# A change to a kernel

A Trainium2 kernel in Tile for eight cores. Each change is traced through the code before it is run; then its result is given, and at the end why.

## The inputs

From the reference program:

~~~python
kernel_name = 'mk_decoder_preln_d1_seqx_r4_754e92'
~~~

The reference program's inputs, by name, type and shape, before any split over the cores:

~~~text
x: bfloat16 [8, 512, 256]
ctx_1024: bfloat16 [8, 64, 256]
L0_attn_qkv_w: bfloat16 [768, 256]
L0_attn_qkv_b: bfloat16 [768]
L0_attn_proj_w: bfloat16 [256, 256]
L0_attn_proj_b: bfloat16 [256]
L0_ffn_w_router: bfloat16 [8, 256]
L0_ffn_w1_stack: bfloat16 [8, 256, 256]
L0_ffn_w2_stack: bfloat16 [8, 256, 256]
L0_ffn_ws1: bfloat16 [512, 256]
L0_ffn_ws2: bfloat16 [256, 512]
~~~

## The kernel

This version passes the check below. Lines that stand in the diff are not repeated here, as marked.

~~~python
import numpy as np
from concourse import bass, mybir
DT = mybir.dt
ACT = mybir.ActivationFunctionType
ALU = mybir.AluOpType
AX = mybir.AxisListType
CORES = ("core_a", "core_b", "hbm")
GROUPS = [list(range(8))]
def input_shard_spec():
    return {
        "x": (CORES, None, None),
        "ctx_1024": (CORES, None, None),
        "L0_ffn_w1_stack": (CORES, None, None),
        "L0_ffn_w2_stack": (CORES, None, None),
# ... lines 15 to 20 stand in the diff
    out = outs[0]
    EPS = 1e-5
    P = 128
# ... lines 24 to 64 stand in the diff
    nc.sync.dma_start(out=w2[:], in_=ins["L0_ffn_w2_stack"][0].rearrange("(m p) c -> p m c", p=P))
    ws1 = cpool.tile([P, P], bf, name="ws1")
# ... lines 67 to 183 stand in the diff
        return wall[:, e, 512 + ft * 256:512 + (ft + 1) * 256]
    def ws1T(k, ft):
# ... lines 186 to 282 stand in the diff
            r = wpool.tile([P, 4, P], bf, name="r")
            if wB is None:
                nc.vector.tensor_scalar(out=r[:], in0=ps[:], scalar1=0.0, scalar2=None, op0=ALU.max)
# ... lines 286 to 333 stand in the diff
~~~

## The check

Each version is built for the chip and then run in the instruction-level simulator with its race detector on. The run must end, and the outputs must be finite and agree with the reference within bounds. A version can fail by a data race, a semaphore race, a deadlock, NaN or inf, wrong values, a read of memory that it has not written, or a refusal by the build. The simulator fills memory that was never written with NaN and refuses most reads of bytes that still belong to an earlier tile. Tile gives a tile its slot at its first write; tiles of one tag take their slots in the order in which the code first writes them, while other ready work may be reordered; a deadlock over slots is found when the kernel is built.

## Change 1, to the kernel above

~~~diff
--- before.py
+++ after.py
@@ -15,6 +15,9 @@
         "L0_ffn_ws1": (("core_b", "hbm"), "core_a"),
         "L0_ffn_ws2": ("core_a", ("core_b", "hbm")),
     }
+class Job:
+    def __init__(self, gen, ready):
+        self.gen, self.ready, self.front = gen, ready, True
 def kernel(tc, ins, outs):
     nc = tc.nc
     bf, f32 = DT.bfloat16, DT.float32
@@ -24,41 +27,47 @@
     cpool = tc.alloc_tile_pool(name="const", bufs=1)
     wpool = tc.alloc_tile_pool(name="work", bufs=3)
     spool = tc.alloc_tile_pool(name="small", bufs=4)
-    epool = tc.alloc_tile_pool(name="epool", bufs=5)
+    epool = tc.alloc_tile_pool(name="epool", bufs=4)
     psc = tc.alloc_tile_pool(name="psc", bufs=2, space=bass.MemoryType.PSUM)
     pav = tc.alloc_tile_pool(name="pav", bufs=1, space=bass.MemoryType.PSUM)
     pup = tc.alloc_tile_pool(name="pup", bufs=1, space=bass.MemoryType.PSUM)
     pdn = tc.alloc_tile_pool(name="pdn", bufs=1, space=bass.MemoryType.PSUM)
     pms = tc.alloc_tile_pool(name="pms", bufs=1, space=bass.MemoryType.PSUM)
+    def sc(shape, dt, name):
+        return psc.tile(shape, dt, name=name, tag="sc")
+    def av_(shape, dt, name):
+        return pav.tile(shape, dt, name=name, tag="av")
+    def up_(shape, dt, name):
+        return pup.tile(shape, dt, name=name, tag="up")
+    def dn(shape, dt, name):
+        return pdn.tile(shape, dt, name=name, tag="dn")
+    def ms(shape, dt, name):
+        return pms.tile(shape, dt, name=name, tag="ms")
+    order = tc.manual_schedule(engines={mybir.EngineType.PE})
+    order.__enter__()
     x_sb = cpool.tile([P, 4, 256], bf, name="x_sb")
-    xin = ins["x"][0].rearrange("(t p) d -> p t d", p=P)
-    for t in range(4):
-        nc.sync.dma_start(out=x_sb[:, t, :], in_=xin[:, t, :])
-    wqkv = cpool.tile([P, 6, 256], bf, name="wqkv")
-    nc.scalar.dma_start(out=wqkv[:], in_=ins["L0_attn_qkv_w"].rearrange("(m p) c -> p m c", p=P))
-    m = np.zeros((P, 18), np.float32)
-    pp = np.arange(P) // 16
-    for par in range(2):
-        m[:, par] = pp % 2 == par
-    for j in range(8):
-        m[:, 2 + j] = pp == j
-        m[:, 10 + j] = np.arange(P) == 16 * (j ^ 1)
+    xin = ins["x"][0].rearrange("(p t) d -> p t d", t=4)
+    wqkv = cpool.tile([P, 3, 2, 256], bf, name="wqkv")
+    win = ins["L0_attn_qkv_w"].rearrange("(a p m) c -> p a m c", p=P, m=2)
+    nc.sync.dma_start(out=x_sb[:, 0:2], in_=xin[:, 0:2])
+    nc.scalar.dma_start(out=x_sb[:, 2:4], in_=xin[:, 2:4])
+    nc.sync.dma_start(out=wqkv[:, 1], in_=win[:, 1])
+    nc.scalar.dma_start(out=wqkv[:, 0], in_=win[:, 0])
+    bqr = cpool.tile([4, P], bf, name="bqr")
+    nc.sync.dma_start(out=bqr[:], in_=ins["L0_attn_qkv_b"][0:512].rearrange("(m p) -> m p", p=P))
+    m = np.zeros((P, 4), np.float32)
+    pp = np.arange(P)
+    m[:, 0] = (pp // 16) % 2 == 0
+    m[:, 1] = (pp // 16) % 2 == 1
+    m[:, 2] = pp % 32 == 16
+    m[:, 3] = pp % 32 == 0
     mask_d = nc.inline_tensor(m, name="head_masks")
-    mask = cpool.tile([P, 18], f32, name="mask")
-    nc.scalar.dma_start(out=mask[:], in_=mask_d[:, :])
-    bqk = cpool.tile([P, 4], bf, name="bqk")
+    mask = cpool.tile([P, 4], f32, name="mask")
+    nc.sync.dma_start(out=mask[:], in_=mask_d[:, :])
+    nc.scalar.dma_start(out=wqkv[:, 2], in_=win[:, 2])
     bvB = cpool.tile([P, 256], bf, name="bvB")
     bpB = cpool.tile([P, 256], bf, name="bpB")
-    with nc.allow_non_contiguous_dma("bias columns"):
-        nc.scalar.dma_start(out=bqk[:], in_=ins["L0_attn_qkv_b"][0:512].rearrange("(m p) -> p m", p=P))
-    nc.scalar.dma_start(out=bvB[:], in_=ins["L0_attn_qkv_b"][512:768].unsqueeze(0).broadcast_to([P, 256]))
-    nc.scalar.dma_start(out=bpB[:], in_=ins["L0_attn_proj_b"][:].unsqueeze(0).broadcast_to([P, 256]))
-    wp = cpool.tile([P, 2, 256], bf, name="wp")
-    nc.sync.dma_start(out=wp[:], in_=ins["L0_attn_proj_w"].rearrange("(m p) c -> p m c", p=P))
-    ctx = cpool.tile([64, 256], bf, name="ctx")
-    nc.sync.dma_start(out=ctx[:], in_=ins["ctx_1024"][0])
-    wr = cpool.tile([8, 256], bf, name="wr")
-    nc.sync.dma_start(out=wr[:], in_=ins["L0_ffn_w_router"][:, :])
+    nc.sync.dma_start(out=bvB[:], in_=ins["L0_attn_qkv_b"][512:768].unsqueeze(0).broadcast_to([P, 256]))
     w1 = cpool.tile([P, 2, 256], bf, name="w1")
     nc.sync.dma_start(out=w1[:], in_=ins["L0_ffn_w1_stack"][0].rearrange("(m p) c -> p m c", p=P))
     w2 = cpool.tile([P, 2, 256], bf, name="w2")
@@ -67,117 +76,157 @@
     nc.sync.dma_start(out=ws1[:], in_=ins["L0_ffn_ws1"][:, :])
     ws2 = cpool.tile([P, P], bf, name="ws2")
     nc.sync.dma_start(out=ws2[:], in_=ins["L0_ffn_ws2"][:, :])
+    wp = cpool.tile([P, 2, 256], bf, name="wp")
+    nc.sync.dma_start(out=wp[:], in_=ins["L0_attn_proj_w"].rearrange("(m p) c -> p m c", p=P))
+    nc.sync.dma_start(out=bpB[:], in_=ins["L0_attn_proj_b"][:].unsqueeze(0).broadcast_to([P, 256]))
+    ctx = cpool.tile([64, 256], bf, name="ctx")
+    nc.sync.dma_start(out=ctx[:], in_=ins["ctx_1024"][0])
+    wr = cpool.tile([8, 256], bf, name="wr")
+    nc.sync.dma_start(out=wr[:], in_=ins["L0_ffn_w_router"][:, :])
+    neghalf = cpool.tile([P, 4], f32, name="neghalf")
+    nc.gpsimd.memset(neghalf[:], -0.5)
+    warm = cpool.tile([P, 1], f32, name="warm")
+    nc.scalar.activation(out=warm[:], in_=neghalf[:, 0:1], func=ACT.Exp)
     ident = cpool.tile([P, P], bf, name="ident")
     nc.gpsimd.memset(ident[:], 0.0)
     nc.gpsimd.affine_select(out=ident[:], in_=ident[:], compare_op=ALU.not_equal, fill=1.0,
                             base=0, pattern=[[-1, P]], channel_multiplier=1)
-    neghalf = cpool.tile([P, 4], f32, name="neghalf")
-    nc.gpsimd.memset(neghalf[:], -0.5)
-    bias = cpool.tile([P, 3, 2], f32, name="bias")
-    for par in range(2):
-        nc.gpsimd.tensor_scalar(out=bias[:, par, :], in0=bqk[:, 0:2], scalar1=mask[:, par:par + 1],
-                                scalar2=None, op0=ALU.mult)
-    nc.gpsimd.tensor_copy(out=bias[:, 2, :], in_=bqk[:, 2:4])
-    xb = cpool.tile([P, 4, 256], f32, name="xb")
-    wT = cpool.tile([P, 2, 768], bf, name="wT")
-    wpT = cpool.tile([P, 2, 256], bf, name="wpT")
+    km = [cpool.tile([P, 2, 512], bf, name=f"km{j}") for j in range(8)]
+    for j in range(5):
+        nc.vector.memset(km[j][:], 0.0)
+    for j in range(5, 8):
+        nc.gpsimd.memset(km[j][:], 0.0)
+    vaug = cpool.tile([P, 4, 16, 17], bf, name="vaug")
+    nc.gpsimd.memset(vaug[:, :, :, 16:17], 1.0)
     def tp(ps, src):
         nc.tensor.transpose(ps, src, ident[:src.shape[0], :src.shape[0]])
-    pw = psc.tile([P, 2, 4, P], bf, name="pw", tag="sc")
-    for k in range(2):
-        for mm in range(4):
-            tp(pw[:, k, mm, :], wqkv[:, mm, k * P:(k + 1) * P])
-    nc.scalar.copy(wT[:, :, 0:512], pw[:].rearrange("p k m f -> p k (m f)"))
-    pw2 = psc.tile([P, 2, 2, 2, P], bf, name="pw2", tag="sc")
-    for k in range(2):
-        for mm in range(2):
-            tp(pw2[:, 0, k, mm, :], wqkv[:, 4 + mm, k * P:(k + 1) * P])
-            tp(pw2[:, 1, k, mm, :], wp[:, mm, k * P:(k + 1) * P])
-    nc.scalar.copy(wT[:, :, 512:768], pw2[:, 0].rearrange("p k m f -> p k (m f)"))
-    nc.scalar.copy(wpT[:], pw2[:, 1].rearrange("p k m f -> p k (m f)"))
-    def norm_stats(src, rstd, mv):
+    def stats(src, mv):
         st = spool.tile([P, 6], f32, name="st")
         nc.vector.bn_stats(out=st[:], in_=src)
         nc.vector.bn_aggr(out=mv, in_=st[:])
     mv1 = cpool.tile([P, 4, 2], f32, name="mv1")
     rs1 = cpool.tile([P, 4], f32, name="rs1")
+    ve1 = cpool.tile([P, 4], f32, name="ve1")
     xh = cpool.tile([P, 4, 256], bf, name="xh")
-    xhT = cpool.tile([P, 2, 512], bf, name="xhT")
-    for t in range(4):
-        norm_stats(x_sb[:, t, :], None, mv1[:, t, :])
-    ve = cpool.tile([P, 4], f32, name="ve")
-    nc.vector.tensor_scalar(out=ve[:], in0=mv1[:, :, 1], scalar1=EPS, scalar2=None, op0=ALU.add)
-    nc.gpsimd.tensor_tensor(out=rs1[:], in0=ve[:], in1=neghalf[:], op=ALU.pow)
+    xhT = cpool.tile([P, 2, 4, P], bf, name="xhT")
+    for hf in range(2):
+        for t in (2 * hf, 2 * hf + 1):
+            stats(x_sb[:, t, :], mv1[:, t, :])
+        s_ = slice(2 * hf, 2 * hf + 2)
+        nc.vector.tensor_scalar(out=ve1[:, s_], in0=mv1[:, s_, 1], scalar1=EPS, scalar2=None, op0=ALU.add)
+        nc.gpsimd.tensor_tensor(out=rs1[:, s_], in0=ve1[:, s_], in1=neghalf[:, s_], op=ALU.pow)
     for t in range(4):
         nc.vector.tensor_scalar(out=xh[:, t, :], in0=x_sb[:, t, :], scalar1=mv1[:, t, 0:1],
                                 scalar2=rs1[:, t:t + 1], op0=ALU.subtract, op1=ALU.mult)
-    px = psc.tile([P, 2, 4, P], bf, name="px", tag="sc")
-    for t in range(4):
-        for k in range(2):
-            tp(px[:, k, t, :], xh[:, t, k * P:(k + 1) * P])
+    wT = cpool.tile([P, 2, 768], bf, name="wT")
+    wpT = cpool.tile([P, 2, 256], bf, name="wpT")
+    bias = cpool.tile([P, 2, 4], f32, name="bias")
+    bqk = cpool.tile([P, 4], f32, name="bqk")
+    for a, pool in ((1, up_), (0, dn)):
+        pw = pool([P, 2, 2, P], bf, "pw")
+        for k in range(2):
+            for mm in range(2):
+                tp(pw[:, k, mm, :], wqkv[:, a, mm, k * P:(k + 1) * P])
+        nc.scalar.copy(wT[:, :, a * 256:(a + 1) * 256].rearrange("q k (p m) -> q k m p", m=2), pw[:])
+    pq = av_([P, 4], bf, "pq")
+    tp(pq[:], bqr[:])
+    nc.vector.tensor_copy(out=bqk[:], in_=pq[:])
+    for par in range(2):
+        nc.gpsimd.tensor_scalar(out=bias[:, par, :], in0=bqk[:], scalar1=mask[:, par:par + 1],
+                                scalar2=None, op0=ALU.mult)
+        nc.gpsimd.tensor_scalar(out=bias[:, par, 2:4], in0=bias[:, par, 2:4],
+                                scalar1=mask[:, 2 + par:3 + par], scalar2=None, op0=ALU.add)
+    for hf in range(2):
+        px = sc([P, 2, 2, P], bf, "px")
+        for i in range(2):
+            for k in range(2):
+                tp(px[:, k, i, :], xh[:, 2 * hf + i, k * P:(k + 1) * P])
+        dst = xhT[:, :, 2 * hf:2 * hf + 2, :]
+        if hf == 0:
+            nc.vector.tensor_copy(out=dst, in_=px[:])
+        else:
+            nc.scalar.copy(dst, px[:])
+    qm = [cpool.tile([P, 2, 512], bf, name=f"qm{par}") for par in range(2)]
+    kp = [cpool.tile([P, 2, 512], bf, name=f"kp{par}") for par in range(2)]
+    def qk_proj(mt, a):
+        ps = (up_ if a else dn)([P, 512], f32, "psqk")
+        for k in range(2):
+            nc.tensor.matmul(ps[:], lhsT=wT[:, k, a * 256 + mt * P:a * 256 + (mt + 1) * P],
+                             rhs=xhT[:, k].rearrange("q t p -> q (t p)"), start=k == 0, stop=k == 1)
+        dst = kp if a else qm
+        bi = bias[:, :, a * 2 + mt:a * 2 + mt + 1]
+        for par in range(2) if a else (1, 0):
+            if par == 0 if a else par == 1:
+                nc.scalar.activation(out=dst[par][:, mt, :], in_=ps[:], func=ACT.Identity,
+                                     bias=bi[:, par], scale=mask[:, par:par + 1])
+            else:
+                nc.vector.tensor_scalar(out=dst[par][:, mt, :], in0=ps[:], scalar1=mask[:, par:par + 1],
+                                        scalar2=bi[:, par], op0=ALU.mult, op1=ALU.add)
+    def k_heads(mt):
+        for g in range(4):
+            r = slice(32 * g, 32 * g + 32)
+            for par in range(2):
+                nc.vector.tensor_copy(out=km[2 * g + par][r, mt, :], in_=kp[par][r, mt, :])
+    qk_proj(0, 1)
+    qk_proj(0, 0)
+    k_heads(0)
+    pv = ms([P, 2, 2, P], bf, "pv")
     for k in range(2):
-        nc.vector.tensor_copy(out=xhT[:, k, :], in_=px[:, k].rearrange("p t f -> p (t f)"))
-    qm = [cpool.tile([P, 2, 512], bf, name=f"qm{par}") for par in range(2)]
-    kT = cpool.tile([P, 2, 512], bf, name="kT")
-    km = [cpool.tile([P, 2, 512], bf, name=f"km{j}") for j in range(8)]
-    vaug = cpool.tile([P, 4, 16, 17], bf, name="vaug")
-    nc.gpsimd.memset(vaug[:, :, :, 16:17], 1.0)
-    for mt in range(2):
-        for a in (1, 0):
-            ps = psc.tile([P, 512], f32, name="psqk", tag="sc")
+        for mm in range(2):
+            tp(pv[:, k, mm, :], wqkv[:, 2, mm, k * P:(k + 1) * P])
+    nc.scalar.copy(wT[:, :, 512:768].rearrange("q k (p m) -> q k m p", m=2), pv[:])
+    for tt in range(2):
+        ps = (ms if tt else av_)([P, 2, 256], f32, "psv")
+        for i in range(2):
             for k in range(2):
-                nc.tensor.matmul(ps[:], lhsT=wT[:, k, a * 256 + mt * P:a * 256 + (mt + 1) * P],
-                                 rhs=xhT[:, k, :], start=k == 0, stop=k == 1)
-            if a == 1:
-                nc.scalar.activation(out=kT[:, mt, :], in_=ps[:], func=ACT.Identity, bias=bias[:, 2, mt:mt + 1])
-                for j in range(8):
-                    nc.vector.tensor_scalar(out=km[j][:, mt, :], in0=kT[:, mt, :], scalar1=mask[:, 2 + j:3 + j],
-                                            scalar2=mask[:, 10 + j:11 + j], op0=ALU.mult, op1=ALU.add)
-            else:
-                nc.scalar.activation(out=qm[0][:, mt, :], in_=ps[:], func=ACT.Identity,
-                                     bias=bias[:, 0, mt:mt + 1], scale=mask[:, 0:1])
-                nc.scalar.activation(out=qm[1][:, mt, :], in_=ps[:], func=ACT.Identity,
-                                     bias=bias[:, 1, mt:mt + 1], scale=mask[:, 1:2])
-        if mt == 0:
-            for tt in range(2):
-                ps = psc.tile([P, 2, 256], f32, name="psv", tag="sc")
-                for i in range(2):
-                    t = 2 * tt + i
-                    for k in range(2):
-                        nc.tensor.matmul(ps[:, i, :], lhsT=xhT[:, k, t * P:(t + 1) * P],
-                                         rhs=wT[:, k, 512:768], start=k == 0, stop=k == 1)
-                for i in range(2):
-                    nc.vector.tensor_tensor(out=vaug[:, 2 * tt + i, :, 0:16],
-                                            in0=ps[:, i].rearrange("p (h e) -> p h e", e=16),
-                                            in1=bvB[:].rearrange("p (h e) -> p h e", e=16), op=ALU.add)
-    for t in range(4):
-        nc.gpsimd.tensor_tensor(out=xb[:, t, :], in0=x_sb[:, t, :], in1=bpB[:], op=ALU.add)
-    ctxT = cpool.tile([P, 2, 64], bf, name="ctxT")
-    wrT = cpool.tile([P, 2, 8], bf, name="wrT")
-    pc = pms.tile([P, 2, 72], bf, name="pc", tag="ms")
-    for k in range(2):
-        tp(pc[:, k, 0:64], ctx[:, k * P:(k + 1) * P])
-        tp(pc[:, k, 64:72], wr[:, k * P:(k + 1) * P])
-    nc.vector.tensor_scalar(out=ctxT[:], in0=pc[:, :, 0:64], scalar1=1.0 / 16, scalar2=None, op0=ALU.mult)
-    nc.vector.tensor_copy(out=wrT[:], in_=pc[:, :, 64:72])
+                nc.tensor.matmul(ps[:, i, :], lhsT=xhT[:, k, 2 * tt + i, :], rhs=wT[:, k, 512:768],
+                                 start=k == 0, stop=k == 1)
+        for i in range(2):
+            nc.vector.tensor_tensor(out=vaug[:, 2 * tt + i, :, 0:16],
+                                    in0=ps[:, i].rearrange("p (h e) -> p h e", e=16),
+                                    in1=bvB[:].rearrange("p (h e) -> p h e", e=16), op=ALU.add)
+    qk_proj(1, 1)
+    qk_proj(1, 0)
+    k_heads(1)
     mine = cpool.tile([P, 10, P], bf, name="mine")
-    pa = pup.tile([P, 8, P], bf, name="pa", tag="up")
-    for mm in range(2):
-        for k in range(2):
-            tp(pa[:, k * 2 + mm, :], w1[:, mm, k * P:(k + 1) * P])
-            tp(pa[:, 4 + k * 2 + mm, :], w2[:, mm, k * P:(k + 1) * P])
-    pb = pdn.tile([P, 2, P], bf, name="pb", tag="dn")
-    tp(pb[:, 0, :], ws1[:])
-    tp(pb[:, 1, :], ws2[:])
-    nc.vector.tensor_copy(out=mine[:, 0:8, :], in_=pa[:])
-    nc.vector.tensor_copy(out=mine[:, 8:10, :], in_=pb[:])
     wall = cpool.tile([P, 8, 1280], bf, name="wall")
     every = [cpool.tile([P, 8, 256], bf, name=f"every{b}") for b in range(4)]
     coll = tc.collective(replica_groups=GROUPS, shared_outs=[wall[:]] + [t[:] for t in every], sems=5)
     cc = coll.__enter__()
-    inc = cc.remote_dma_broadcast_einops(wall[:], mine[:].rearrange("p a b -> p (a b)"),
-                                         remote_sem=cc.sems[4], repeat="R p f -> S p R f")
-    cc.wait_inc(cc.sems[4], inc, acquire=[wall[:]])
+    xb = cpool.tile([P, 4, 256], f32, name="xb")
+    ctxT = cpool.tile([P, 2, 64], bf, name="ctxT")
+    wrT = cpool.tile([P, 2, 8], bf, name="wrT")
+    def prep():
+        pa = up_([P, 8, P], bf, "pa")
+        for mm in range(2):
+            for k in range(2):
+                tp(pa[:, k * 2 + mm, :], w1[:, mm, k * P:(k + 1) * P])
+                tp(pa[:, 4 + k * 2 + mm, :], w2[:, mm, k * P:(k + 1) * P])
+        nc.vector.tensor_copy(out=mine[:, 0:8, :], in_=pa[:])
+        yield 0.6, 0.0
+        pb = dn([P, 2, P], bf, "pb")
+        tp(pb[:, 0, :], ws1[:])
+        tp(pb[:, 1, :], ws2[:])
+        nc.vector.tensor_copy(out=mine[:, 8:10, :], in_=pb[:])
+        inc = cc.remote_dma_broadcast_einops(wall[:], mine[:].rearrange("p a b -> p (a b)"),
+                                             remote_sem=cc.sems[4], repeat="R p f -> S p R f")
+        cc.wait_inc(cc.sems[4], inc, acquire=[wall[:]])
+        yield 0.15, 0.0
+        pc = ms([P, 2, 72], bf, "pc")
+        for k in range(2):
+            tp(pc[:, k, 0:64], ctx[:, k * P:(k + 1) * P])
+            tp(pc[:, k, 64:72], wr[:, k * P:(k + 1) * P])
+        nc.vector.tensor_scalar(out=ctxT[:], in0=pc[:, :, 0:64], scalar1=1.0 / 16, scalar2=None, op0=ALU.mult)
+        nc.vector.tensor_copy(out=wrT[:], in_=pc[:, :, 64:72])
+        yield 0.2, 1.0
+        pw2 = ms([P, 2, 2, P], bf, "pw2")
+        for k in range(2):
+            for mm in range(2):
+                tp(pw2[:, k, mm, :], wp[:, mm, k * P:(k + 1) * P])
+        nc.vector.tensor_copy(out=wpT[:].rearrange("q k (m p) -> q k m p", m=2), in_=pw2[:])
+        for t in range(4):
+            nc.gpsimd.tensor_tensor(out=xb[:, t, :], in0=x_sb[:, t, :], in1=bpB[:], op=ALU.add)
+        yield 0.3, 0.0
     def w1T(e, k, ft):
         return wall[:, e, (k * 2 + ft) * P:(k * 2 + ft + 1) * P]
     def w2T(e, ft):
@@ -186,97 +235,95 @@
         return wall[:, 4 * k + ft, 1024:1152]
     def ws2T(ft, ch):
         return wall[:, 4 * ch + ft, 1152:1280]
-    def attention(b):
-        av = pav.tile([P, 16, 17], f32, name="av", tag="av")
-        for mt in range(2):
-            for jp in range(4):
-                ps = psc.tile([P, 2, 4, P], f32, name="ps", tag="sc")
-                for par in range(2):
-                    for kt in range(4):
-                        nc.tensor.matmul(ps[:, par, kt, :], lhsT=km[2 * jp + par][:, mt, kt * P:(kt + 1) * P],
-                                         rhs=qm[par][:, mt, b * P:(b + 1) * P], start=True, stop=True)
-                e = epool.tile([P, 2, 4, P], bf, name="e")
-                nc.scalar.activation(out=e[:], in_=ps[:], func=ACT.Exp, scale=0.25)
-                for par in range(2):
-                    h = 8 * mt + 2 * jp + par
-                    for kt in range(4):
-                        nc.tensor.matmul(av[:, h, :], lhsT=e[:, par, kt, :], rhs=vaug[:, kt, h, :],
-                                         start=kt == 0, stop=kt == 3)
+    chunks = [(b, mt, g) for b in range(4) for mt in range(2) for g in range(4)]
+    es, avs = {}, {}
+    def scores(i):
+        b, mt, g = chunks[i]
+        ps = sc([P, 2, 4, P], f32, "ps")
+        for par in range(2):
+            for kt in range(4):
+                nc.tensor.matmul(ps[:, par, kt, :], lhsT=km[2 * g + par][:, mt, kt * P:(kt + 1) * P],
+                                 rhs=qm[par][:, mt, b * P:(b + 1) * P], start=True, stop=True)
+        es[i] = epool.tile([P, 2, 4, P], bf, name="e")
+        nc.scalar.activation(out=es[i][:], in_=ps[:], func=ACT.Exp, scale=0.25)
+    def values(i):
+        b, mt, g = chunks[i]
+        if b not in avs:
+            avs[b] = av_([P, 16, 17], f32, "av")
+        av, e = avs[b], es.pop(i)
+        for par in range(2):
+            h = 8 * mt + 2 * g + par
+            for kt in range(4):
+                nc.tensor.matmul(av[:, h, :], lhsT=e[:, par, kt, :], rhs=vaug[:, kt, h, :],
+                                 start=kt == 0, stop=kt == 3)
+    def normalize(b):
+        av = avs.pop(b)
         rc = spool.tile([P, 16, 1], f32, name="rc")
         nc.vector.reciprocal(out=rc[:], in_=av[:, :, 16:17])
         o = wpool.tile([P, 16, 16], bf, name="o")
         nc.vector.tensor_tensor(out=o[:], in0=av[:, :, 0:16], in1=rc[:].broadcast_to([P, 16, 16]), op=ALU.mult)
         return o
-    def transpose2(src, name, on_act=False):
-        ps = pms.tile([P, 2, P], bf, name="pst", tag="ms")
+    tail = [False]
+    def transpose2(src, name):
+        ps = ms([P, 2, P], bf, "pst")
         for k in range(2):
             tp(ps[:, k, :], src[:, k * P:(k + 1) * P])
         dst = wpool.tile([P, 2, P], bf, name=name)
-        if on_act:
-            nc.scalar.copy(dst[:], ps[:])
-        else:
-            nc.vector.tensor_copy(out=dst[:], in_=ps[:])
+        nc.vector.tensor_copy(out=dst[:], in_=ps[:])
         return dst
-    def layer_norm(src, name):
+    def centered(src, name):
         mv = spool.tile([P, 2], f32, name="mv")
-        norm_stats(src, None, mv[:])
-        v = spool.tile([P, 1], f32, name="v")
+        stats(src, mv[:])
+        h = wpool.tile([P, 256], bf, name=name)
+        nc.vector.tensor_scalar(out=h[:], in0=src, scalar1=mv[:, 0:1], scalar2=None, op0=ALU.subtract)
+        v = spool.tile([P, 1], f32, name="v" + name)
         nc.vector.tensor_scalar(out=v[:], in0=mv[:, 1:2], scalar1=EPS, scalar2=None, op0=ALU.add)
-        rs = spool.tile([P, 1], f32, name="rs")
+        rs = spool.tile([P, 1], f32, name="rs" + name)
         nc.gpsimd.tensor_tensor(out=rs[:], in0=v[:], in1=neghalf[:, 0:1], op=ALU.pow)
-        h = wpool.tile([P, 256], bf, name=name)
-        nc.vector.tensor_scalar(out=h[:], in0=src, scalar1=mv[:, 0:1], scalar2=rs[:],
-                                op0=ALU.subtract, op1=ALU.mult)
-        return h
-    def post(b, o):
+        return h, v, rs
+    def post(b, o, job):
         oT = transpose2(o[:].rearrange("p h e -> p (h e)"), "oT")
-        pj = pms.tile([P, 256], f32, name="pj", tag="ms")
+        yield 0.15, 0.7
+        pj = ms([P, 256], f32, "pj")
         for k in range(2):
             nc.tensor.matmul(pj[:], lhsT=oT[:, k, :], rhs=wpT[:, k, :], start=k == 0, stop=k == 1)
         x1 = wpool.tile([P, 256], f32, name="x1")
         nc.vector.tensor_tensor(out=x1[:], in0=pj[:], in1=xb[:, b, :], op=ALU.add)
-        h2 = layer_norm(x1[:], "h2")
+        h2, v2, rs2 = centered(x1[:], "h2")
+        yield 0.27, 1.5
         h2T = transpose2(h2[:], "h2T")
-        lg = pms.tile([P, 64], f32, name="lg", tag="ms")
+        yield 0.15, 0.7
+        lg = ms([P, 64], f32, "lg")
         for k in range(2):
             nc.tensor.matmul(lg[:], lhsT=h2T[:, k, :], rhs=ctxT[:, k, :], start=k == 0, stop=k == 1)
         nm = spool.tile([P, 1], f32, name="nm")
         nc.vector.tensor_reduce(out=nm[:], in_=lg[:], axis=AX.X, op=ALU.max, negate=True)
+        nmr = spool.tile([P, 1], f32, name="nmr")
+        nc.vector.tensor_tensor(out=nmr[:], in0=nm[:], in1=rs2[:], op=ALU.mult)
         pe = wpool.tile([P, 64], bf, name="pe")
         sm = spool.tile([P, 1], f32, name="sm")
-        nc.scalar.activation(out=pe[:], in_=lg[:], func=ACT.Exp, bias=nm[:], accum_out=sm[:])
+        nc.scalar.activation(out=pe[:], in_=lg[:], func=ACT.Exp, bias=nmr[:], scale=rs2[:], accum_out=sm[:])
         r2 = spool.tile([P, 1], f32, name="r2")
         nc.vector.reciprocal(out=r2[:], in_=sm[:])
-        pt = pms.tile([64, P], bf, name="pt", tag="ms")
+        yield 0.08, 1.3
+        pt = ms([64, P], bf, "pt")
         tp(pt[:], pe[:])
         peT = wpool.tile([64, P], bf, name="peT")
         nc.vector.tensor_copy(out=peT[:], in_=pt[:])
-        xo = pms.tile([P, 256], f32, name="xo", tag="ms")
+        yield 0.1, 0.6
+        xo = ms([P, 256], f32, "xo")
         nc.tensor.matmul(xo[:], lhsT=peT[:], rhs=ctx[:], start=True, stop=True)
         x2 = wpool.tile([P, 256], f32, name="x2")
         nc.vector.scalar_tensor_tensor(out=x2[:], in0=xo[:], scalar=r2[:], in1=x1[:], op0=ALU.mult, op1=ALU.add)
-        h3 = layer_norm(x2[:], "h3")
+        h3, v3, rs3 = centered(x2[:], "h3")
+        yield 0.15, 1.6
         h3T = transpose2(h3[:], "h3T")
-        rl = pms.tile([P, 8], f32, name="rl", tag="ms")
-        for k in range(2):
-            nc.tensor.matmul(rl[:], lhsT=h3T[:, k, :], rhs=wrT[:, k, :], start=k == 0, stop=k == 1)
-        m8 = spool.tile([P, 8], f32, name="m8")
-        nc.vector.max(out=m8[:], in_=rl[:])
-        nm8 = spool.tile([P, 1], f32, name="nm8")
-        nc.vector.tensor_scalar(out=nm8[:], in0=m8[:, 0:1], scalar1=-0.5, scalar2=None, op0=ALU.mult)
-        e8 = spool.tile([P, 8], f32, name="e8")
-        nc.scalar.activation(out=e8[:], in_=rl[:], func=ACT.Exp, scale=0.5, bias=nm8[:])
-        sw = spool.tile([P, 8], bf, name="sw")
-        nc.vector.scalar_tensor_tensor(out=sw[:], in0=rl[:], scalar=m8[:, 1:2], in1=e8[:],
-                                       op0=ALU.is_ge, op1=ALU.mult)
-        s2 = spool.tile([P, 8], f32, name="s2")
-        gs = spool.tile([P, 1], f32, name="gs")
-        nc.vector.scalar_tensor_tensor(out=s2[:], in0=sw[:], scalar=1.0, in1=sw[:],
-                                       op0=ALU.mult, op1=ALU.mult, accum_out=gs[:])
-        gr = spool.tile([P, 1], f32, name="gr")
-        nc.vector.reciprocal(out=gr[:], in_=gs[:])
-        def up(tiles, wB, i):
-            ps = (psc if last else pup).tile([P, 4, P], f32, name="psu", tag="sc" if last else "up")
+        iv = spool.tile([P, 1], f32, name="iv")
+        nc.vector.reciprocal(out=iv[:], in_=v3[:])
+        yield 0.15, 0.6
+        job.front = False
+        def up(tiles, wB, on_pool):
+            ps = (sc if tail[0] else up_)([P, 4, P], f32, "psu")
             for i, wf in enumerate(tiles):
                 for k in range(2):
                     nc.tensor.matmul(ps[:, i, :], lhsT=wf(k), rhs=h3T[:, k, :], start=k == 0, stop=k == 1)
@@ -286,48 +333,127 @@
             else:
                 nc.vector.scalar_tensor_tensor(out=r[:], in0=ps[:], scalar=0.0, in1=wB[:], op0=ALU.max, op1=ALU.mult)
             s = wpool.tile([P, 4, P], bf, name="s")
-            if last:
+            if tail[0]:
                 nc.scalar.activation(out=s[:], in_=r[:], func=ACT.Square)
+            elif on_pool:
+                nc.gpsimd.tensor_tensor(out=s[:], in0=r[:], in1=r[:], op=ALU.mult)
             else:
-                nc.gpsimd.tensor_tensor(out=s[:], in0=r[:], in1=r[:], op=ALU.mult)
+                nc.vector.tensor_tensor(out=s[:], in0=r[:], in1=r[:], op=ALU.mult)
             return s
-        last = b == 3
-        s = up([lambda k, ft=ft: ws1T(k, ft) for ft in range(4)], None, 0)
-        pd = pdn.tile([P, 2, 256], f32, name="pd", tag="dn")
-        for ch in range(2):
-            for ft in range(4):
-                nc.tensor.matmul(pd[:, 0, ch * P:(ch + 1) * P], lhsT=s[:, ft, :], rhs=ws2T(ft, ch),
-                                 start=ft == 0, stop=ft == 3)
-        acc = wpool.tile([P, 256], f32, name="acc")
-        nc.vector.tensor_tensor(out=acc[:], in0=pd[:, 0, :], in1=x2[:], op=ALU.add)
-        for eh in range(2):
-            wps = (psc if last else pup).tile([P, 4, P], f32, name="wps", tag="sc" if last else "up")
+        rl = ms([P, 8], f32, "rl")
+        for k in range(2):
+            nc.tensor.matmul(rl[:], lhsT=h3T[:, k, :], rhs=wrT[:, k, :], start=k == 0, stop=k == 1)
+        m8 = spool.tile([P, 8], f32, name="m8")
+        nc.vector.max(out=m8[:], in_=rl[:])
+        hr = spool.tile([P, 1], f32, name="hr")
+        nc.vector.tensor_scalar(out=hr[:], in0=rs3[:], scalar1=0.5, scalar2=None, op0=ALU.mult)
+        nm8 = spool.tile([P, 1], f32, name="nm8")
+        nc.vector.scalar_tensor_tensor(out=nm8[:], in0=m8[:, 0:1], scalar=-1.0, in1=hr[:], op0=ALU.mult, op1=ALU.mult)
+        e8 = spool.tile([P, 8], f32, name="e8")
+        nc.scalar.activation(out=e8[:], in_=rl[:], func=ACT.Exp, scale=hr[:], bias=nm8[:])
+        sw = spool.tile([P, 8], bf, name="sw")
+        nc.vector.scalar_tensor_tensor(out=sw[:], in0=rl[:], scalar=m8[:, 1:2], in1=e8[:],
+                                       op0=ALU.is_ge, op1=ALU.mult)
+        s0 = up([lambda k, ft=ft: ws1T(k, ft) for ft in range(4)], None, True)
+        s2 = spool.tile([P, 8], f32, name="s2")
+        gs = spool.tile([P, 1], f32, name="gs")
+        nc.vector.scalar_tensor_tensor(out=s2[:], in0=sw[:], scalar=1.0, in1=sw[:],
+                                       op0=ALU.mult, op1=ALU.mult, accum_out=gs[:])
+        gr = spool.tile([P, 1], f32, name="gr")
+        nc.vector.reciprocal(out=gr[:], in_=gs[:])
+        gv = spool.tile([P, 1], f32, name="gv")
+        nc.vector.tensor_tensor(out=gv[:], in0=gr[:], in1=iv[:], op=ALU.mult)
+        yield 0.6, 0.9
+        pd = dn([P, 2, 256], f32, "pd")
+        def weights(eh):
+            wps = (sc if tail[0] else up_)([P, 4, P], f32, "wps")
             for i in range(4):
                 e = 4 * eh + i
                 nc.tensor.matmul(wps[:, i, :], lhsT=sw[:, e:e + 1].broadcast_to([P, P]), rhs=ident[:],
                                  start=True, stop=True)
             wB = wpool.tile([P, 4, P], bf, name="wB")
-            if last:
-                nc.scalar.copy(wB[:], wps[:])
-            else:
-                nc.vector.tensor_copy(out=wB[:], in_=wps[:])
-            for ft in range(2):
-                s = up([lambda k, e=4 * eh + i: w1T(e, k, ft) for i in range(4)], wB, 1)
-                for i in range(4):
-                    nc.tensor.matmul(pd[:, 1, :], lhsT=s[:, i, :], rhs=w2T(4 * eh + i, ft),
-                                     start=eh == 0 and ft == 0 and i == 0, stop=eh == 1 and ft == 1 and i == 3)
+            nc.scalar.copy(wB[:], wps[:])
+            return wB
+        def group(eh, ft, wB, on_pool):
+            return up([lambda k, e=4 * eh + i: w1T(e, k, ft) for i in range(4)], wB, on_pool)
+        def down(eh, ft, s):
+            for i in range(4):
+                nc.tensor.matmul(pd[:, 1, :], lhsT=s[:, i, :], rhs=w2T(4 * eh + i, ft),
+                                 start=eh == 0 and ft == 0 and i == 0, stop=eh == 1 and ft == 1 and i == 3)
+        wB = weights(0)
+        yield 0.27, 0.8
+        s1 = group(0, 0, wB, False)
+        yield 0.53, 0.0
+        for ch in range(2):
+            for ft in range(4):
+                nc.tensor.matmul(pd[:, 0, ch * P:(ch + 1) * P], lhsT=s0[:, ft, :], rhs=ws2T(ft, ch),
+                                 start=ft == 0, stop=ft == 3)
+        acc = wpool.tile([P, 256], f32, name="acc")
+        nc.vector.scalar_tensor_tensor(out=acc[:], in0=pd[:, 0, :], scalar=iv[:], in1=x2[:],
+                                       op0=ALU.mult, op1=ALU.add)
+        yield 0.53, 0.3
+        s2_ = group(0, 1, wB, True)
+        yield 0.53, 0.0
+        down(0, 0, s1)
+        yield 0.53, 0.3
+        wB = weights(1)
+        yield 0.27, 0.8
+        s3 = group(1, 0, wB, False)
+        yield 0.53, 0.0
+        down(0, 1, s2_)
+        yield 0.53, 0.3
+        s4 = group(1, 1, wB, False)
+        yield 0.53, 0.0
+        down(1, 0, s3)
+        yield 0.53, 0.6
+        down(1, 1, s4)
         ob = wpool.tile([P, 256], bf, name="ob")
-        nc.vector.scalar_tensor_tensor(out=ob[:], in0=pd[:, 1, :], scalar=gr[:], in1=acc[:], op0=ALU.mult, op1=ALU.add)
+        nc.vector.scalar_tensor_tensor(out=ob[:], in0=pd[:, 1, :], scalar=gv[:], in1=acc[:], op0=ALU.mult, op1=ALU.add)
         inc = cc.remote_dma_broadcast_einops(every[b][:], ob[:], remote_sem=cc.sems[b], repeat="R p f -> S p R f")
         cc.wait_inc(cc.sems[b], inc, acquire=[every[b][:]])
-        nc.sync.dma_start(out=out[:, b * P:(b + 1) * P, :].rearrange("r p d -> p r d"), in_=every[b][:])
-    prev = None
-    for b in range(4):
-        if prev is not None:
-            post(*prev)
-        o = attention(b)
-        prev = (b, o)
-    post(*prev)
+        nc.sync.dma_start(out=out.rearrange("r (p t) d -> t p r d", t=4)[b], in_=every[b][:])
+        yield 0.53, 0.0
+    jobs = [Job(prep(), 0.0)]
+    T = 0.0
+    ffn_from = 14.0
+    def run(T, budget):
+        used = 0.0
+        while used < budget:
+            backs = [j for j in jobs if not j.front][:1] if T >= ffn_from else []
+            due = [j for j in jobs if j.ready <= T + used and (j.front or j in backs)]
+            if not due:
+                break
+            j = min(due, key=lambda j: not j.front)
+            try:
+                c, d = next(j.gen)
+            except StopIteration:
+                jobs.remove(j)
+                continue
+            used += c
+            j.ready = T + used + d
+        return used
+    scores(0)
+    scores(1)
+    for i in range(32):
+        if i + 2 < 32:
+            scores(i + 2)
+        values(i)
+        used = run(T, 0.55)
+        T += max(0.95, 0.75 + used)
+        if i % 8 == 7:
+            b = i // 8
+            o = normalize(b)
+            j = Job(None, T + 0.8)
+            j.gen = post(b, o, j)
+            jobs.append(j)
+    tail[0] = True
+    while jobs:
+        used = run(T, 0.5)
+        if not used and jobs:
+            used = max(0.01, min(j.ready for j in jobs) - T)
+            T = max(T, ffn_from)
+        T += used
     coll.__exit__(None, None, None)
+    order.__exit__(None, None, None)
     for p in (pms, pdn, pup, pav, psc, epool, spool, wpool, cpool):
         p.release()
~~~

### Trace

1. Hunks in order.
   - `Job` class: host-side bookkeeping only.
   - Pools: `epool` goes from 5 to 4 bufs. Helpers use tags sc (2 bufs), av, up, dn, ms (1 each). A manual PE order is opened.
   - Loads: x becomes `(p t)`, qkv weights become `(a p m)`, bias rows go to `bqr`, the mask is [P,4].
   - Setup: `km` memsets, transposes through up/dn/av/sc/ms, `bias` [P,2,4], `kp`, `k_heads`.
   - `prep` generator: fills `mine`, broadcasts on sems[4], writes `ctxT`, `wrT`, `wpT`, `xb`.
   - Attention: split into `scores`, `values`, `normalize`.
   - `post`: a generator with `centered` and deferred rstd, using tags s, h3T, x2, sw, dn.
   - Driver: `run`, `jobs`, a tail; the out DMA is viewed as `t p r d`.

2. Token order. `xin` puts token 4p+t at x_sb[p,t]. Block b therefore holds tokens 4p+b, and `out.rearrange("r (p t) d -> t p r d", t=4)[b]` writes those same rows. Keys and `vaug` share one permutation, which the sum over keys ignores. Indices agree.

3. Weight order. wqkv[p,a,m] is row 256a+2p+m. The transpose puts it in pw[:,k,m,p], and the copy target `"q k (p m) -> q k m p"` places it at column 256a+2p+m. This gives natural order for a=0,1 and for v through `pv`. `wp` keeps `(m p)` on both sides.

4. Bias and masks. `bqr` [4,128] transposes to `pq` [128,4]; its count is even, so the paired 2-byte transpose writes fill whole words. Columns 0,1 are q and 2,3 are k. `bi = bias[:, :, a*2+mt:...]` selects the right one. Does the added 1 in `bias[:, par, 2:4]` disturb scores? For par 0 it lands on rows p%32==16, where qm[0] is zero by mask 0. For par 1 it lands on p%32==0, where qm[1] is zero. It contributes 0.
   `km[j]` is zeroed whole, then rows 32g..32g+31 are copied for both mt, so every byte is written before `scores`. Each copy starts in one quadrant.

5. PSUM space: sc is 2 x 4 KiB = 4 banks, and av, up, dn, ms are one each, 8 in all. The largest new tenants, `psv` and `psqk`, are 2 KiB and `pa` is 2 KiB, so each fits a bank. ScalarE and VectorE both read one `psqk` bank; the Trainium skill makes that a collision if simultaneous, and Tile orders same-bank pairs of engines within a tensor.

6. Accumulation bits. The Trainium skill's PSUM page says a first matmul clears the bits of the whole bank on the 32-partition quadrants it writes. In `pd`, both `pd[:, 0]` groups finish before `down(0,0,s1)` starts `pd[:, 1]`; its later parts use start false, and nothing else starts in that bank. In `av` each head finishes its four kt before the next head. Could another job start in dn midway? `backs = [...][:1]` lets only one job past its front, and `prep`'s `pb` is long finished. Closed.

7. Attention slots. At trip i, e(i), e(i+1), e(i+2) are live: 3 of 4. ps(i+2) reuses the slot of ps(i), freed by Exp(i), which precedes it in code. av(1) is first written at i=8, after `normalize(0)` at i=7. The last trips make no new scores. No cycle here.

8. Can the fixed PE order and the interleaved jobs exhaust a tag? The driver by hand:
   - `prep` runs at i=0 (0.6), i=1 (0.15 and 0.2) and i=3 (0.3). T is 4.45 after i=3 and 8.25 after i=7.
   - Job 0 steps at i=9, 10, 12, 13, 15, 16, 18. At i=19 (T=18.99) it sets `front = False` and makes s0.
   - Job 0 then does weights(0) near i=20, s1 at 21, pd0 at 22, s2_ at 23, down(0,0) at 24.
   - Job 1 makes its own s0 at i=25 while job 0 is still in its back part. Live s: s2_ and s0'.
   - Job 0: s3 at i=27 (3 live), down(0,1) at 28, s4 at 29 (3 live), down(1,0) at 30, down(1,1) at 31.

9. Tail. Job 0 ends at T=36.78; job 1 does weights(0). Job 2 makes s0'' near 37.85, so s0' and s0'' are live. Job 1's s1' makes 3; pd0 frees s0'; s2_' makes 3; down(0,0) frees s1'; s3' makes 3; and so on. Job 3 makes s0''' only near 46.3, when job 1 is over. The count never passes 3, equal to `wpool` bufs. Tile takes slots from a free pool, so the long-held s0'' does not block by rotation. A fourth live s would have had to wait for a slot, a deadlock if the fixed PE order put its reader before the last reads of the other three.

10. Other tags. h3T: job 0 last reads it in group(1,1) at i=29, and job 3 writes its own near 45.6, so at most jobs 1, 2, 3 hold it: 3 of 3. x2 lives from `xo` to `acc`; job 3's comes after job 1's acc. sw lives to weights(1), at most 3 of 4. x1, wB, r, o and acc are shorter. `iv` and `rs3` stay under 4. Every ms, up and sc tile is consumed within its own section, before a yield, so bufs=1 suffices.

11. Collective. `mine` is fully written in `prep` before the broadcast, and `wait_inc(cc.sems[4], ..., acquire=[wall[:]])` precedes all uses of wall, first at i=19. Jobs end in the order 0 to 3 on all cores, with one semaphore each. `coll` exits before `order`, properly nested.

12. Arithmetic. h2 and h3 now lack rstd. Logits: exp(rs2*lg + nm*rs2) is exact since rs2>0. Router: hr=0.5*rs3, nm8=-m8*hr, giving the former half-exponent; the top-2 test is unaffected by a positive scale. Squared ReLU lacks rs3², and `iv`=1/(var+eps) supplies it in acc and, through gv=gr*iv, in ob. bf16 is relative, so precision is similar; only a near-tied router choice could flip.

13. Operands. Scale and bias `[P,1]` f32 pointers are legal on ScalarE. GpSimd touches only SBUF (bias, s, xb, rs). VectorE has at most one PSUM tensor input everywhere: `rl` with e8, `pd` with iv and x2. `neghalf` is memset before `warm` and pow. `wT`'s three parts, `wpT`, `ctxT` and `wrT` are written before the posts begin at i=9.
    SBUF growth is small: `kp` adds 4 KiB, while kT and one e buffer go.

14. Weighing: no fault was met. The riskiest access is s0'' of job 2 beside job 1's s buffers in the tag of three; `down(0, 0, s1)` placed before `group(1, 0, ...)` and the single back job keep it at three. The residual risk is slot handling under the manual PE order. The forecast is a pass.

Verdict before the run: it passes the check (chance of passing: 77 in 100).

### Result

The version passed the check.

## Why change 1 passed

A near version deadlocked:

~~~text
concourse.bass_interp.DeadlockException: Deadlock detected!
Tile pd_1423 (needed by I-1485, InstMatmult from kernel.py::389) is waiting for a slot of tag 'dn' of pool 'pdn' (bufs=1); all of that tag's slots are held by pd_1145.
If the tiles on a line above must be live at the same time, raise bufs= for their tag or give some of them another tag.
Core 0, ins I-1486, InstMatmult from kernel.py::389 deadlocked waiting for instruction I-1485, InstMatmult from kernel.py::389 to start in instruction I-1486
Core 0, ins I-1487, InstMatmult from kernel.py::389 deadlocked waiting for instruction I-1486, InstMatmult from kernel.py::389 to start in instruction I-1487
[cut]
~~~

From that version to this one:

~~~diff
--- before.py
+++ after.py
@@ -420,5 +420,6 @@
         used = 0.0
         while used < budget:
-            due = [j for j in jobs if j.ready <= T + used and (j.front or T >= ffn_from)]
+            backs = [j for j in jobs if not j.front][:1] if T >= ffn_from else []
+            due = [j for j in jobs if j.ready <= T + used and (j.front or j in backs)]
             if not due:
                 break
@@ -451,4 +452,5 @@
         if not used and jobs:
             used = max(0.01, min(j.ready for j in jobs) - T)
+            T = max(T, ffn_from)
         T += used
     coll.__exit__(None, None, None)
~~~

The easiest break is tag dn, one buffer, which holds each block's `pd` from its first shared-expert matmul until `ob` has read it. In the passing version job 0 holds it from i=22 to i=31, and job 1 makes its `s0` already at i=25. Only `backs = [j for j in jobs if not j.front][:1]` keeps job 1 out of its later sections: job 1, no longer front and not first among the back jobs, is not due until job 0 is removed, then takes `weights(0)` at T=36.78.

The near version let every ready job past its front be due once T had reached `ffn_from`. Its message says `pd_1423`, first written by I-1485, waits for dn while `pd_1145` holds it. The message does not name jobs. Running the near version's driver by hand gives job 2 as the waiter and job 1 as the holder: job 0 still ends at i=31, before job 1's first `pd` matmul, and in the tail job 2's first `pd` matmul is emitted after job 1's `down(0, 1, s2_)` but before its `down(1, 0, s3)` and `down(1, 1, s4)`. PE order is fixed by `tc.manual_schedule`, so job 1's remaining `down` matmuls, placed later on PE, cannot start; `ob` then never reads `pd_1145`, and the slot is never released.

The rule comes from code and message together: with one slot and a fixed PE order, the old tile's last matmul must precede the new tile's first. The other changed line, `T = max(T, ffn_from)`, does nothing here, since the tail starts at T=36.78, above 14.0.

On a chip. No chip run of this version is shown, and a pass in the simulator leaves that open.

The trace in hindsight. The forecast was right. Step 6 decided it: it asked whether another job could start in dn midway and closed that with `[...][:1]`. Its words "lets only one job past its front" are not exact: job 1 passes its front at i=25 while job 0 is still in its back part, and the line only keeps it from going on. Steps 8 and 9 recount correctly: at most three `s` tiles live, against three buffers. Step 10 is false in "x1, wB, r, o and acc are shorter": for job 0, `x2` lives from i=16 to i=22, while `acc` lives from i=22 to i=31. It is still harmless, because one back job means one live `acc`. Step 14 ranked the `s` tag as riskiest, while the neighbouring run broke on dn. The pass settles the doubt about slots under the manual order, since a deadlock over slots is found when the kernel is built; for the near-tied router choice of step 12 it shows, for these inputs in the simulator, only that the outputs stayed within bounds.

To carry over. When generators are interleaved by hand under a fixed PE order, check for each single-buffer tag that the old tile's last matmul is emitted before the next tile's first, and find the scheduler line that enforces it.
